# A change to a kernel

A Trainium2 kernel in raw Bass. Each change is traced through the code before it is run; then its result is given, and at the end why.

## The inputs

From the reference program:

~~~python
kernel_name = 'mk_seq_postln_d1_jaxref_r8_f0c93c'
~~~

The reference program's inputs, by name, type and shape:

~~~text
L0_attn_x: float32 [8, 512, 256]
L0_attn_Wq: float32 [16, 256, 16]
L0_attn_bq: float32 [16, 16]
L0_attn_Wk: float32 [16, 256, 16]
L0_attn_bk: float32 [16, 16]
L0_attn_Wv: float32 [16, 256, 16]
L0_attn_bv: float32 [16, 16]
L0_attn_Wo: float32 [256, 256]
L0_attn_bo: float32 [256]
L0_ffn_gate_w: float32 [256, 768]
L0_ffn_up_w: float32 [256, 768]
L0_ffn_down_w: float32 [768, 256]
L0_ffn_gate_scale: float32 [768]
L0_ffn_up_scale: float32 [768]
L0_ffn_down_scale: float32 [256]
~~~

## The kernel

This version passes the check below. Parts that the changes do not touch are left out, as marked.

~~~python
import concourse.bass as bass
from concourse import mybir
from concourse.alu_op_type import AluOpType as ALU
from contextlib import ExitStack
F32 = mybir.dt.float32
F32R = mybir.dt.float32r
BF16 = mybir.dt.bfloat16
FP8 = mybir.dt.float8e4
ACT = mybir.ActivationFunctionType
AX = mybir.AxisListType
def layer(nc, x, xT_in, wq, bq, wk, bk, wv, bv, wo, bo, gate_w, up_w, down_w, gate_s, up_s, down_s, out):
    B, T, C = x.shape
    D = 16
    H = C // D
    HG = 4
    G = H // HG
    P = 128
    TB = T // P
    KC = C // P
    I = gate_w.shape[1]
    IC = I // P
    SCALE = float(D) ** -0.5
    EPS = 1e-5
    NP = 6
    RM, RP = 2, 2 + NP * D
    MG = 5
    RA = RP + -(-P // MG)
    R0 = RP // 32 * 32
    HW = 32
    NCONST = 2
    NLATE = 5
    CONSTS = 8 + 2 * MG
    QC = KC * I // 4
    NQ = 3 * KC * I // QC
    QW = 8 * NQ // 3
    W = B * G
    NU = 10
    NM = 6
    q_scratch = nc.dram_tensor("q_scratch", (H * D, NP, T), BF16, kind="Internal").ap()
    k_scratch = nc.dram_tensor("k_scratch", (H * D, NP, T), BF16, kind="Internal").ap()
    m_scratch = nc.dram_tensor("m_scratch", (G, TB, RM, HG, P), BF16, kind="Internal").ap()
    ctx = ExitStack()
    with ctx:
        def sb(name, shape, dt=F32):
            return ctx.enter_context(nc.sbuf_tensor(name, shape, dt))
        def sem(name):
            return ctx.enter_context(nc.semaphore(name))
        ident = sb("ident", [P, P])
        ident_bf = sb("ident_bf", [P, P], BF16)
        half = sb("half", [P, TB])
# ... lines 51 to 53 left out
        s_gate, s_up = sb("s_gate", [P, IC]), sb("s_up", [P, IC])
        w_gate, w_up = sb("w_gate", [P, KC, I], F32R), sb("w_up", [P, KC, I], F32R)
        w_down = sb("w_down", [P, IC, C], F32R)
# ... lines 57 to 66 left out
        moments2 = sb("moments2", [P, TB, 2])
        veps2, rstd2 = sb("veps2", [P, TB]), sb("rstd2", [P, TB])
# ... lines 69 to 75 left out
        def carve(cols, dt=F32):
            return place[0].enter_context(nc.sbuf_tensor(next(names), [P, cols], dt))[:, :]
# ... lines 78 to 95 left out
        hT_h, hT_l = (carve(2 * KC * T, F32R).rearrange("p (z k t) -> p z k t", z=2, k=KC) for _ in range(2))
        sgate = carve(3 * T).rearrange("p (z t) -> p z t", z=3)
        f_full = carve(3 * T).rearrange("p (z t) -> p z t", z=3)
        f_h, f_l = (carve(2 * IC * T, F32R).rearrange("p (z k t) -> p z k t", z=2, k=IC) for _ in range(2))
        ps = ctx.enter_context(nc.psum_tensor("ps", [P, 8, T], F32))
        MX, TM, YB, MB = 2, 5, 6, 7
        max_bf = ps[:, TM, :].bitcast(BF16)
        row_halves = [ps[0:RM, bank, :].bitcast(BF16) for bank in (0, YB)]
        GATE, UP, DOWN = (2, 3, 0), (4, 5, 1), 6
        LAST = (6, 7, 2, 4)
        resid_v = resid[:, :].rearrange("p (n b c) -> p n b c", n=B, b=TB)
        means_v = means[:, :].rearrange("p (n b) -> p n b", n=B)
        rstd_v = rstd[:, :].rearrange("p (n b) -> p n b", n=B)
        q_in, k_in, bias_in = sem("q_in"), sem("k_in"), sem("bias_in")
        const_in, late_in = sem("const_in"), sem("late_in")
        warm_ready, act_warmed, zeros_loaded = sem("warm_ready"), sem("act_warmed"), sem("zeros_loaded")
        pool_const = sem("pool_const")
        mask_filled, mask_filled_late = sem("mask_filled"), sem("mask_filled_late")
        dve_const = sem("dve_const")
# ... lines 115 to 132 left out
        yT_out = sem("yT_out")
# ... lines 134 to 136 left out
        o_full, o_out = sem("o_full"), sem("o_out")
# ... lines 138 to 141 left out
        hhi_ready, hlo_ready = sem("hhi_ready"), sem("hlo_ready")
        gu_full, sg_ready, f_ready = sem("gu_full"), sem("sg_ready"), sem("f_ready")
        fhi_ready, flo_ready = sem("fhi_ready"), sem("flo_ready")
        down_full, down_out = sem("down_full"), sem("down_out")
        ysum_ready, veps2_ready, rstd2_ready = sem("ysum_ready"), sem("veps2_ready"), sem("rstd2_ready")
        st2_ready, mom2_ready, y_ready = sem("st2_ready"), sem("mom2_ready"), sem("y_ready")
        stored = sem("stored")
        def wait(eng, s, value):
            if value > 0:
                eng.wait_ge(s, value)
        ONES = 1.0019378662109375
        def fill_mask(eng, stack, rows, g):
            return eng.tensor_copy(stack[R0:RA, g:g + 2].rearrange("p g h (b t) -> p (g h b) t", b=TB),
                                   rows[R0:RA, :].unsqueeze(1).to_broadcast([RA - R0, 2 * HG * TB, P]))
        block = ctx.enter_context(nc.Block())
        MAXIMA = ((3, (0, 1)), (2, (0, 1)), (3, (2, 3)), (2, (2, 3)), (1, (0, 1, 2, 3)), (0, (0, 1, 2, 3)))
        def max_cols(u, h):
            i, heads = MAXIMA[u]
            at = (h - heads[0]) * (T if i > 1 else P * (i + 1))
            return MX + 2 * (u % 2) + at // T, at % T
        def prob_cols(j, h):
            return ((h, 0), (HG + h, 0), (2 * HG + h // 2, 2 * P * (h % 2)), (HG + h, 3 * P))[j]
        def groups_done(n, t):
            return NU * (G * n + 2 * t + 2)
        def attention_over(eng):
            for s, count in [(st_full, NU * W), (max_full, NM * W), (pv_done, 2 * W), (mT_full, W),
                             (late_in, 16 * NLATE)]:
                eng.wait_ge(s, count)
            for k in range(4):
                eng.wait_ge(part_stored[k], 48 * B)
                eng.wait_ge(lo_ready[k], B)
                eng.wait_ge(mrow_stored[k], 16 * (B if k else B - 1))
        @block.sync
        def _(sp):
# ... lines 176 to 190 left out
            def load_stack(n, g):
                t = g // 2
                if n:
                    sp.wait_ge(st_full, NU * (G * (n - 1) + g + 1))
                sp.wait_ge(part_stored[2 * t], (n + 1) * 48)
                sp.wait_ge(part_stored[2 * t + 1], (n + 1) * 48)
                rows = slice(64 * g, 64 * g + 64)
                sp.dma_start(q_st[RM:RP, g], q_scratch[rows].rearrange("(h d) a t -> (d a) h t", d=D)).then_inc(stack_loaded[g], 16)
                sp.dma_start(k_st[RM:RP, g], k_scratch[rows].rearrange("(h d) a t -> (d a) h t", d=D)).then_inc(stack_loaded[g], 16)
                if n:
                    sp.dma_start(q_st[0:RM, g], zero_rows[:, :].unsqueeze(1).to_broadcast([RM, HG, T])).then_inc(stack_loaded[g], 16)
            def store_mrow(n, g):
                sp.wait_ge(mT_out, n * G + g + 1)
                sp.dma_start(m_scratch[g].rearrange("i a h p -> (i a h) p"), mrow[0:TB * RM * HG, :]).then_inc(mrow_stored[g], 16)
            def load_mrow(n, g):
                sp.wait_ge(mrow_stored[g], (n + 1 if g else n) * 16)
                sp.dma_start(q_st[0:RM, g].rearrange("a h (i p) -> a h i p", i=TB),
                             m_scratch[g].rearrange("i a h p -> a h i p")).then_inc(mrow_loaded[g], 16)
            def load_xT(n):
                wait(sp, v_full, 2 * (n - 1))
                wait(sp, qk_full, 4 * (n - 1))
                sp.dma_start(xT[:, n % 2], xT_in[n]).then_inc(xT_loaded[n % 2], 16)
            def load_x(n):
                sp.dma_start(resid_v[:, n], x[n].rearrange("(b p) c -> p b c", p=P)).then_inc(x_loaded[n % 2], 16)
            def load_raw(m):
                w, q = ((gate_w, KC), (up_w, KC), (down_w, IC))[m]
                sp.dma_start(w_raw[m][:].rearrange("p (k n) -> p k n", k=q),
                             w.rearrange("(k p) n -> p k n", p=P)).then_inc(w_loaded[m], 16)
# ... lines 219 to 281 left out
        def _(pool):
            pool.memset(mask_q[:], 0.0).then_inc(pool_const, 1)
            pool.memset(mask_k[:], 0.0).then_inc(pool_const, 1)
            pool.memset(ident_bf[:], 0.0).then_inc(pool_const, 1)
            pool.memset(ident[:], 0.0).then_inc(pool_const, 1)
            pool.memset(half[:], -0.5).then_inc(pool_const, 1)
            done = [5]
            def refill(tile, fill, compare, base, pattern, channel):
                pool.wait_ge(pool_const, done[0])
                pool.affine_select(out=tile, in_=tile, compare_op=compare, fill=fill, base=base,
                                   pattern=pattern, channel_multiplier=channel).then_inc(pool_const, 1)
                done[0] += 1
# ... lines 294 to 300 left out
            assert done[0] == CONSTS
            pool.memset(k_st[0:RM, 2:G].rearrange("p g h t -> p (g h t)").bitcast(F32), ONES).then_inc(mask_filled_late, 1)
            def add_bias(n):
                pool.wait_ge(x_loaded[n % 2], (n // 2 + 1) * 16)
                if n == 0:
                    pool.wait_ge(late_in, 16 * NLATE)
                r = resid_v[:, n]
                pool.tensor_tensor(r, r, b_o[:].unsqueeze(1).to_broadcast([P, TB, C]), ALU.add).then_inc(xb_ready, 1)
            def lo_part(n, k):
                pool.wait_ge(mid_ready[k], n + 1)
                pool.tensor_tensor(part[:, k, 2, :], rest[:, k % 2, :], part[:, k, 1, :], ALU.subtract).then_inc(lo_ready[k], 1)
            def mask_units(w, first, last, blocks, pattern):
                pool.wait_ge(exp_done, NU * w + last + 1)
                pool.affine_select(out=blocks, in_=blocks, compare_op=ALU.is_ge, fill=0.0, base=0,
                                   pattern=[*pattern, [1, P]], channel_multiplier=-1).then_inc(masked, 1)
            def take_rstd(n):
                pool.wait_ge(veps_ready, n + 1)
                pool.tensor_tensor(rstd_v[:, n], veps[:], half[:], ALU.pow).then_inc(rstd_ready, 1)
            for n in range(B):
                for g in range(G):
# ... lines 321 to 325 left out
                        add_bias(n)
                    mask_units(w, 4, 7, probs[:, HG:2 * HG, 0:P], [[0, HG]])
                    mask_units(w, 4, 7, probs[:, HG:2 * HG, 3 * P:T], [[0, HG]])
                    mask_units(w, 8, 9, probs[:, 2 * HG:NU, :].rearrange("p u (v t) -> p (u v) t", v=2)[:, :, 0:P], [[0, HG]])
                    if split:
                        lo_part(n + 1, g + 1)
                    if g == 3 and n:
                        take_rstd(n - 1)
            attention_over(pool)
            def f_lo(n, par, ic):
                pool.wait_ge(fhi_ready, n * IC + ic + 1)
                pool.tensor_tensor(f_l[:, par, ic, :], f_full[:, ic % 3, :], f_h[:, par, ic, :].bitcast(F32),
                                   ALU.subtract).then_inc(flo_ready, 1)
            def take_rstd2(n):
                pool.wait_ge(veps2_ready, n + 1)
                pool.tensor_tensor(rstd2[:], veps2[:], half[:], ALU.pow).then_inc(rstd2_ready, 1)
            for ic in range(IC):
                f_lo(0, 0, ic)
                if ic == 4:
                    take_rstd(B - 1)
            for n in range(B):
                if n + 1 < B:
                    for ic in range(IC - 1):
                        f_lo(n + 1, 1 - n % 2, ic)
                take_rstd2(n)
                if n + 1 < B:
                    f_lo(n + 1, 1 - n % 2, IC - 1)
        @block.scalar
        def _(act):
            def hi_part(n, k, bank=MB):
                bias = (b_q if k % 2 == 0 else b_k)[:, k // 2:k // 2 + 1]
                wait(act, part_stored[k], n * 48)
                act.wait_ge(qk_full, n * 4 + k + 1)
                act.activation(part[:, k, 0, :], ps[:, bank, :], ACT.Identity, bias=bias).then_inc(hi_ready, 1)
            def mid_part(n, k, src=None):
                act.wait_ge(rest_ready, n * 4 + k + 1)
                act.activation(part[:, k, 1, :], rest[:, k % 2, :] if src is None else src, ACT.Copy).then_inc(mid_ready[k], 1)
            def empty_mT(w):
                act.wait_ge(mT_full, w + 1)
                v = w - 1
                wait(act, mrow_stored[v % G], (v // G + 1 if v % G else v // G) * 16)
                act.activation(mrow[0:TB * RM * HG, :], max_bf[0:TB * RM * HG, 0:P], ACT.Copy).then_inc(mT_out, 1)
            def empty_ynT(n, c, bank=TM):
                act.wait_ge(ynT_full, n * 2 + c + 1)
                wait(act, o_full, n * 2)
                act.activation(ynT[:, c, :], ps[:, bank, :], ACT.Copy).then_inc(ynT_out, 1)
            def exps(w, u):
                act.wait_ge(st_full, NU * w + u + 1)
                if u == 0:
                    wait(act, pv_done, 2 * (w - 1) + 1)
                if u == HG:
                    wait(act, pv_done, 2 * (w - 1) + 2)
                act.activation(probs[:, u, :], ps[:, u % 2, :], ACT.Exp, scale=SCALE).then_inc(exp_done, 1)
            def empty_y(w):
                act.wait_ge(pv_done, 2 * w + 2)
                wait(act, yt_full, w)
                act.activation(yT, ps[:, YB, :], ACT.Copy).then_inc(yT_out, 1)
            def h_hi(n, par, c, bank):
                act.wait_ge(t_full, n * 2 + c + 1)
                wait(act, gu_full, (n - 1) * IC)
                act.activation(hT_h[:, par, c, :], ps[:, bank, :], ACT.Copy).then_inc(hhi_ready, 1)
            act.dma_start(w_q[:], wq.rearrange("(k p) n -> p k n", p=P)).then_inc(q_in, 16)
            act.dma_start(w_k[:], wk.rearrange("(k p) n -> p k n", p=P)).then_inc(k_in, 16)
# ... lines 389 to 403 left out
            act.wait_ge(rows_full, 1)
            act.activation(q_st[0:RM, 0, 0:2, :].rearrange("a h t -> a (h t)"), row_halves[0], ACT.Copy).then_inc(mT_out, 1)
            for n in range(B):
                for g in range(G):
# ... lines 408 to 435 left out
                    exps(w, 9)
                    if g == 0 and n:
                        empty_ynT(n - 1, 1)
                    if g == 3:
                        empty_ynT(n, 0, MB if last_n else TM)
                    if split:
                        mid_part(n + 1, g + 1)
            empty_y(W - 1)
            attention_over(act)
            def silu(n, ic):
                act.wait_ge(gu_full, n * IC + ic + 1)
                wait(act, f_ready, n * IC + ic - 2)
                act.activation(sgate[:, ic % 3, :], ps[:, GATE[ic % 3], :], ACT.Silu, scale=s_gate[:, ic:ic + 1]).then_inc(sg_ready, 1)
            def f_hi(n, par, ic):
                act.wait_ge(f_ready, n * IC + ic + 1)
                wait(act, down_full, (n - 1) * 2)
                act.activation(f_h[:, par, ic, :], f_full[:, ic % 3, :], ACT.Copy).then_inc(fhi_ready, 1)
            for n in range(B):
                for ic in range(IC):
                    if n == 0 and ic == 2:
                        empty_ynT(B - 1, 1, MB)
                    if n > 0 and n + 1 < B and ic == 4:
                        for c in range(KC):
                            h_hi(n + 1, 1 - n % 2, c, DOWN + c)
                    silu(n, ic)
                    if ic:
                        f_hi(n, n % 2, ic - 1)
                f_hi(n, n % 2, IC - 1)
        @block.vector
        def _(dve):
            dve.memset(zero_rows[:], 0.0).then_inc(dve_const, 1)
            dve.memset(warm[:], 0.0).then_inc(warm_ready, 1)
            dve.memset(k_st[0:RM, 0:2].rearrange("p g h t -> p (g h t)").bitcast(F32), ONES).then_inc(dve_const, 1)
            dve.wait_ge(pool_const, 5 + MG)
            for g in (0, 2):
                fill_mask(dve, q_st, mask_q, g).then_inc(mask_filled, 1)
            def first_rest(k):
                dve.wait_ge(hi_ready, k + 1)
                dve.scalar_tensor_tensor(probs[:, k, :], ps[:, MX + k, :], (b_q, b_k)[k % 2][:, k // 2:k // 2 + 1],
                                         part[:, k, 0, :], ALU.add, ALU.subtract).then_inc(rest_ready, 1)
            def first_lo(k):
                dve.wait_ge(mid_ready[k], 1)
                dve.tensor_tensor(part[:, k, 2, :], probs[:, k, :], part[:, k, 1, :], ALU.subtract).then_inc(lo_ready[k], 1)
            def rest_part(n, k):
                if n > 1 or k > 1:
                    dve.wait_ge(lo_ready[(k + 2) % 4], n if k < 2 else n + 1)
                dve.wait_ge(hi_ready, n * 4 + k + 1)
                dve.scalar_tensor_tensor(rest[:, k % 2, :], ps[:, MB, :], (b_q, b_k)[k % 2][:, k // 2:k // 2 + 1],
                                         part[:, k, 0, :], ALU.add, ALU.subtract).then_inc(rest_ready, 1)
            def quantize(q):
                m, op = q // QW, q % QW
# ... lines 487 to 509 left out
            def first_step(w):
                return 3 * (w - 2) + 3 * max(w + 2 - W, 0)
            def take_max(w, u):
# ... lines 513 to 521 left out
                else:
                    src = ps[:, bank, :].rearrange("p (h t) -> p h t", h=HG)
                dve.tensor_reduce(nmax[:, i, heads[0]:heads[-1] + 1], src, AX.X, ALU.max, negate=True).then_inc(max_taken, 1)
            def split_max(w):
                dve.wait_ge(max_taken, NM * w + NM)
                wait(dve, mT_full, w)
                dve.tensor_copy(mpart[:, :, 0, :], nmax).then_inc(mhi_ready, 1)
                dve.wait_ge(mhi_ready, w + 1)
                dve.tensor_tensor(mpart[:, :, 1, :], nmax, mpart[:, :, 0, :], ALU.subtract).then_inc(mpart_ready, 1)
            def normalize_y(w):
                n, g = w // G, w % G
                y = ps[:, YB, :].rearrange("p (b h w) -> p b h w", b=TB, h=HG)
                dve.wait_ge(yt_full, w + 1)
                wait(dve, yn_ready, w)
                dve.reciprocal(rsum, y[:, :, :, D]).then_inc(sum_ready, 1)
                dve.wait_ge(sum_ready, w + 1)
                wait(dve, ynT_full, n * 2)
                dve.tensor_tensor(yn[:, :, HG * D * g:HG * D * (g + 1)].rearrange("p b (h d) -> p b h d", h=HG),
                                  y[:, :, :, 0:D], rsum.unsqueeze(3).to_broadcast([P, TB, HG, D]), ALU.mult).then_inc(yn_ready, 1)
            def empty_v(n, v, bank=MB):
                dve.wait_ge(v_full, n * 2 + v + 1)
                wait(dve, pv_done, 2 * G * (n - 1))
                dve.tensor_tensor(v_st[:, n % 2, 2 * v:2 * v + 2, :, 0:D],
                                  ps[:, bank, :].rearrange("p (b h d) -> p b h d", b=2, h=H),
                                  b_v[:].rearrange("p (h d) -> p h d", d=D).unsqueeze(1).to_broadcast([P, 2, H, D]),
                                  ALU.add).then_inc(v_out, 1)
            def empty_o(n, v):
                dve.wait_ge(o_full, n * 2 + v + 1)
                dve.wait_ge(xb_ready, n + 1)
                r = resid_v[:, n, 2 * v:2 * v + 2, :]
                dve.tensor_tensor(r, ps[:, MB, :].rearrange("p (b c) -> p b c", b=2), r, ALU.add).then_inc(o_out, 1)
            def take_stats(n, tb):
                dve.wait_ge(o_out, n * 2 + 2)
                if tb == 0:
                    wait(dve, mom_copied, n)
                dve.bn_stats(stats[:, tb, :], resid_v[:, n, tb, :]).then_inc(st1_ready, 1)
            def take_moments(n):
                dve.wait_ge(st1_ready, (n + 1) * TB)
                for tb in range(TB):
                    dve.bn_aggr(moments[:, tb, :], stats[:, tb, :]).then_inc(mom_ready, 1)
                wait(dve, rstd_ready, n)
                dve.wait_ge(mom_ready, (n + 1) * TB)
                dve.tensor_scalar(veps[:], moments[:, :, 1], EPS, None, ALU.add).then_inc(veps_ready, 1)
                dve.tensor_copy(means_v[:, n], moments[:, :, 0]).then_inc(mom_copied, 1)
            def norm_in(n):
                dve.wait_ge(rstd_ready, n + 1)
                dve.wait_ge(mom_copied, n + 1)
                for tb in range(TB):
                    r = resid_v[:, n, tb, :]
                    dve.tensor_scalar(r, r, means_v[:, n, tb:tb + 1], rstd_v[:, n, tb:tb + 1],
                                      ALU.subtract, ALU.mult).then_inc(h_ready, 1)
            def h_lo(n, par, c, bank):
                dve.wait_ge(hhi_ready, n * 2 + c + 1)
                dve.tensor_tensor(hT_l[:, par, c, :], ps[:, bank, :], hT_h[:, par, c, :].bitcast(F32), ALU.subtract).then_inc(hlo_ready, 1)
            for k in (0, 2):
                first_rest(k)
# ... lines 578 to 596 left out
            for n in range(B):
                for g in range(G):
# ... lines 599 to 640 left out
                    if more:
                        take_max(w + 2, 4)
                        take_max(w + 2, 5)
                        split_max(w + 2)
                    else:
                        for q in range(3):
                            quantize(first_step(w) + 3 + q)
                    if last_n and g == 1:
                        norm_in(0)
                        norm_in(1)
            normalize_y(W - 1)
            attention_over(dve)
            def fuse(n, ic):
                dve.wait_ge(sg_ready, n * IC + ic + 1)
                wait(dve, flo_ready, n * IC + ic - 2)
                dve.scalar_tensor_tensor(f_full[:, ic % 3, :], ps[:, UP[ic % 3], :], s_up[:, ic:ic + 1],
                                         sgate[:, ic % 3, :], ALU.mult, ALU.mult).then_inc(f_ready, 1)
            def sum_out(n, v):
                dve.wait_ge(down_full, n * 2 + v + 1)
                if v == 0:
                    wait(dve, y_ready, n * TB)
                y = y_sum[:, 2 * v:2 * v + 2]
                if n + 1 < B:
                    down_v = ps[:, DOWN + v, :].rearrange("p (b c) -> p b c", b=2)
                else:
                    down_v = ps[:, LAST[2 * v]:LAST[2 * v + 1] + 1:LAST[2 * v + 1] - LAST[2 * v], 0:C]
                dve.tensor_tensor(y, down_v,
                                  s_down[:].unsqueeze(1).to_broadcast([P, 2, C]), ALU.mult).then_inc(down_out, 1)
                dve.wait_ge(down_out, n * 2 + v + 1)
                dve.tensor_tensor(y, y, resid_v[:, n, 2 * v:2 * v + 2], ALU.add).then_inc(ysum_ready, 1)
            def out_stats(n, v):
                wait(dve, mom2_ready, n * TB)
                dve.wait_ge(ysum_ready, n * 2 + v + 1)
                for tb in (2 * v, 2 * v + 1):
                    dve.bn_stats(stats[:, tb, :], y_sum[:, tb, :]).then_inc(st2_ready, 1)
            def out_moments(n):
                dve.wait_ge(st2_ready, (n + 1) * TB)
                for tb in range(TB):
                    dve.bn_aggr(moments2[:, tb, :], stats[:, tb, :]).then_inc(mom2_ready, 1)
                dve.wait_ge(mom2_ready, (n + 1) * TB)
                dve.tensor_scalar(veps2[:], moments2[:, :, 1], EPS, None, ALU.add).then_inc(veps2_ready, 1)
            def norm_out(n):
                dve.wait_ge(rstd2_ready, n + 1)
                wait(dve, stored, n * 16)
                for tb in range(TB):
                    dve.tensor_scalar(y_out[:, tb, :], y_sum[:, tb, :], moments2[:, tb, 0:1], rstd2[:, tb:tb + 1],
                                      ALU.subtract, ALU.mult).then_inc(y_ready, 1)
            for ic in range(IC):
                fuse(0, ic)
                if ic in (2, 3):
                    empty_o(B - 1, ic - 2)
                if ic == 4:
                    for tb in range(TB):
                        take_stats(B - 1, tb)
                    take_moments(B - 1)
            for n in range(B):
                par, nxt, nxt2 = n % 2, n + 1 < B, n + 2 < B
                if nxt:
                    fuse(n + 1, 0)
                if n:
                    norm_out(n - 1)
                if nxt:
                    fuse(n + 1, 1)
                if nxt2:
                    norm_in(n + 2)
                if nxt:
                    fuse(n + 1, 2)
                sum_out(n, 0)
                if not nxt:
                    out_stats(n, 0)
                sum_out(n, 1)
                if nxt:
                    fuse(n + 1, 3)
                if nxt2:
                    for c in range(KC):
                        h_lo(n + 2, par, c, DOWN + c)
                if nxt:
                    out_stats(n, 0)
                    out_stats(n, 1)
                    fuse(n + 1, 4)
                    out_moments(n)
                    fuse(n + 1, 5)
                else:
                    out_stats(n, 1)
                    out_moments(n)
                    norm_out(n)
        @block.tensor
        def _(pe):
            OUT = {"qk": (rest_ready, 4), "v": (v_out, 2), "ynT": (ynT_out, 2), "o": (o_out, 2), "hT": (hlo_ready, 2)}
            last = [None]
            def take_bank(n, kind, idx):
                if last[0] is not None:
                    ln, lkind, lidx = last[0]
                    s_out, per = OUT[lkind]
                    pe.wait_ge(s_out, ln * per + lidx + 1)
                last[0] = (n, kind, idx)
            def halves(half):
                return range(2) if half is None else (half,)
            def project_qk(n, k, half=None, bank=MB):
                if not half:
                    if bank == MB:
                        take_bank(n, "qk", k)
                    pe.wait_ge(xT_loaded[n % 2], (n // 2 + 1) * 16)
                wt, t = (w_q, w_k)[k % 2], k // 2
                for c in halves(half):
                    m = pe.matmul(ps[:, bank, :], wt[:, c, P * t:P * t + P], xT[:, n % 2, c, :], start=c == 0, stop=c == KC - 1)
                if half != 0:
                    m.then_inc(qk_full, 1)
            def project(half, v, xs, weights, full_sem, bank=MB):
                for q in halves(half):
                    tb = 2 * v + q
                    for c in range(KC):
                        m = pe.matmul(ps[:, bank, C * q:C * q + C], xs[:, c, P * tb:P * tb + P], weights[:, c, :],
                                      start=c == 0, stop=c == KC - 1)
                if half != 0:
                    m.then_inc(full_sem, 1)
            def project_v(n, v, half=None, bank=MB):
                if not half and bank == MB:
                    take_bank(n, "v", v)
                project(half, v, xT[:, n % 2], w_v, v_full, bank)
            def transpose_max(w):
                pe.wait_ge(mpart_ready, w + 1)
                if w >= G and w % G in (1, 2):
                    pe.wait_ge(ynT_out, 2 * (w // G - 1) + w % G)
                pe.transpose(max_bf[0:TB * RM * HG, 0:P], mpart.rearrange("p i a h -> p (i a h)"), ident_bf[:]).then_inc(mT_full, 1)
            def first_rows():
                pe.wait_ge(mpart_ready, 1)
                for v in range(2):
                    for h in range(2):
                        for i in range(TB):
                            m = pe.transpose(row_halves[v][:, T * h + P * i:T * h + P * i + P], mpart[:, i, :, 2 * v + h], ident_bf[:])
                    m.then_inc(mT_full if v else rows_full, 1)
            def transpose_y(w):
                pe.wait_ge(yT_out, w + 1)
                for tb in range(TB):
                    m = pe.transpose(ps[:, YB, P * tb:P * tb + P], yT[:, P * tb:P * tb + P], ident[:])
                m.then_inc(yt_full, 1)
            def transpose_yn(n, c, w=None):
                if w is None:
                    take_bank(n, "ynT", c)
                else:
                    pe.wait_ge(max_taken, NM * min(w + 2, W - 1) + 4)
                pe.wait_ge(yn_ready, n * 4 + 2 * c + 2)
                for tb in range(TB):
                    m = pe.transpose(ps[:, MB if w is None else TM, P * tb:P * tb + P], yn[:, tb, P * c:P * c + P], ident[:])
                m.then_inc(ynT_full, 1)
            def project_o(n, v, half=None):
                if not half:
                    take_bank(n, "o", v)
                    if n == 0:
                        pe.wait_ge(late_in, 16 * NLATE)
                    pe.wait_ge(ynT_out, n * 2 + 1)
                for q in range(2):
                    tb = 2 * v + q
                    for c in range(KC):
                        if half is None or half == (0 if (q, c) == (0, 0) else 1):
                            if c == 1:
                                pe.wait_ge(ynT_out, (n + 1) * 2)
                            m = pe.matmul(ps[:, MB, C * q:C * q + C], ynT[:, c, P * tb:P * tb + P], w_o[:, c, :],
                                          start=c == 0, stop=c == KC - 1)
                if half != 0:
                    m.then_inc(o_full, 1)
# ... lines 803 to 819 left out
            def scores(w, u):
# ... lines 821 to 824 left out
                elif u == 0:
                    pe.wait_ge(mrow_loaded[g], (w // G + 1 if g else w // G) * 16)
                wait(pe, exp_done, NU * w + u - 1)
                if u < HG:
# ... lines 829 to 837 left out
            def attend(w, j):
                g = w % G
                for h in range(HG):
                    u, c0 = prob_cols(j, h)
                    m = pe.matmul(ps[HW * h:HW * h + HW, YB, P * j:T], v_st[:, (w // G) % 2, j, HG * g + h, :],
                                  probs[:, u, c0:c0 + T - P * j], start=j == 0, stop=j == TB - 1)
                return m
            def attend_first(w):
                pe.wait_ge(masked, 4 * w + 1)
                wait(pe, yn_ready, w)
                pe.wait_ge(v_out, 2 * (w // G) + 2)
                attend(w, 0).then_inc(pv_done, 1)
            def attend_rest(w):
                pe.wait_ge(masked, 4 * w + 4)
                attend(w, 1)
                attend(w, 2)
                attend(w, 3).then_inc(pv_done, 1)
            def transpose_h(n, c, bank):
                for tb in range(TB):
                    m = pe.transpose(ps[:, bank, P * tb:P * tb + P], resid_v[:, n, tb, P * c:P * c + P], ident[:])
                m.then_inc(t_full, 1)
            def first_hT(n, c):
                take_bank(n, "hT", c)
                pe.wait_ge(h_ready, (n + 1) * TB)
                transpose_h(n, c, MB)
            def keep_warm(count):
                for _ in range(count):
                    pe.matmul(ps[:, 1, :], warm[:, 0:P], warm[:], start=True, stop=True)
# ... lines 866 to 882 left out
            for u in range(NM):
                scores_max(0, u)
                if u:
                    keep_warm(2)
            def work(n, g, i, half):
                if n + 1 < B and g in (0, 2):
                    project_qk(n + 1, g + i, half)
                elif n and g == 1:
                    project_o(n - 1, i, half)
                elif n + 1 < B and g == 3:
                    project_v(n + 1, i, half)
                elif n + 1 == B and g > 1 and half == 0:
                    first_hT(g - 2, i)
# ... lines 896 to 907 left out
            for n in range(B):
                for g in range(G):
# ... lines 910 to 945 left out
                    if g == 3:
                        transpose_yn(n, 0, w if n + 1 < B else None)
                    if more:
                        scores_max(w + 2, 5)
            attend_rest(W - 1)
            pe.wait_ge(quant, 8 * NQ)
            pe.wait_ge(exp_done, NU * W)
            pe.wait_ge(max_taken, NM * W)
            def make_hT(n):
                pe.wait_ge(h_ready, (n + 1) * TB)
                wait(pe, down_out, (n - 1) * 2)
                for c in range(KC):
                    transpose_h(n, c, DOWN + c)
            def gate_up(n, par, ic):
                if ic == 0:
                    pe.wait_ge(hlo_ready, (n + 1) * 2)
                wait(pe, f_ready, n * IC + ic - 2)
                for wt, bank in ((w_gate, GATE[ic % 3]), (w_up, UP[ic % 3])):
                    for c in range(KC):
                        for hT in (hT_h, hT_l):
                            m = pe.matmul(ps[:, bank, :], wt[:, c, P * ic:P * ic + P], hT[:, par, c, :],
                                          start=c == 0 and hT is hT_h, stop=c == KC - 1 and hT is hT_l)
                m.then_inc(gu_full, 1)
            def down(n, par, nxt):
                wait(pe, down_out, n * 2)
                pe.wait_ge(hlo_ready, (n + 2) * 2 if nxt else B * 2)
                def one(tb, ic, o):
                    for f in (f_h, f_l):
                        m = pe.matmul(o, f[:, par, ic, P * tb:P * tb + P], w_down[:, ic, :],
                                      start=ic == 0 and f is f_h, stop=ic == IC - 1 and f is f_l)
                    return m
                if nxt:
                    for tb in range(TB):
                        for ic in range(IC):
                            if tb == 0:
                                pe.wait_ge(flo_ready, n * IC + ic + 1)
                            m = one(tb, ic, ps[:, DOWN + tb // 2, C * (tb % 2):C * (tb % 2) + C])
                        if tb % 2:
                            m.then_inc(down_full, 1)
                else:
                    for ic in range(IC):
                        pe.wait_ge(flo_ready, n * IC + ic + 1)
                        for tb in range(TB):
                            if tb < 2 or ic > 3:
                                m = one(tb, ic, ps[:, LAST[tb], 0:C])
                            elif ic == 3:
                                for i in range(ic + 1):
                                    one(tb, i, ps[:, LAST[tb], 0:C])
                            if tb % 2 and ic == IC - 1:
                                m.then_inc(down_full, 1)
            gate_up(0, 0, 0)
            transpose_y(W - 1)
            gate_up(0, 0, 1)
            transpose_yn(B - 1, 1)
            gate_up(0, 0, 2)
            project_o(B - 1, 0)
            gate_up(0, 0, 3)
            project_o(B - 1, 1)
            gate_up(0, 0, 4)
            gate_up(0, 0, 5)
            pe.wait_ge(yT_out, W)
            pe.wait_ge(o_out, B * 2)
            for n in range(B):
                par, nxt, nxt2 = n % 2, n + 1 < B, n + 2 < B
                if nxt:
                    for ic in range(3):
                        gate_up(n + 1, 1 - par, ic)
                down(n, par, nxt)
                if nxt:
                    gate_up(n + 1, 1 - par, 3)
                if nxt2:
                    make_hT(n + 2)
                if nxt:
                    gate_up(n + 1, 1 - par, 4)
                    gate_up(n + 1, 1 - par, 5)
def kernel(**inputs):
    import numpy as np
    import concourse.bacc as bacc
    from concourse import mybir as mb
    from concourse.bass_utils import run_bass_kernel_spmd as run
    a = {n[3:]: np.ascontiguousarray(v) for n, v in inputs.items()}
    for n in ("attn_Wq", "attn_Wk", "attn_Wv"):
        a[n] = np.ascontiguousarray(a[n].transpose(1, 0, 2)).reshape(a[n].shape[1], -1)
    for n in ("attn_bq", "attn_bk", "attn_bv"):
        a[n] = a[n].reshape(-1)
    for n in ("attn_bq", "attn_bk", "ffn_gate_scale", "ffn_up_scale"):
        a[n] = np.ascontiguousarray(a[n].reshape(-1, 128).T)
    b, t, c = a["attn_x"].shape
    a["attn_xT"] = np.ascontiguousarray(a["attn_x"].reshape(b, t, c // 128, 128).transpose(0, 3, 2, 1))
    nc = bacc.Bacc("TRN2", target_bir_lowering=False, num_devices=1)
    names = ["attn_x", "attn_xT", "attn_Wq", "attn_bq", "attn_Wk", "attn_bk", "attn_Wv", "attn_bv", "attn_Wo", "attn_bo",
             "ffn_gate_w", "ffn_up_w", "ffn_down_w", "ffn_gate_scale", "ffn_up_scale", "ffn_down_scale"]
    args = [nc.dram_tensor("in_" + n, a[n].shape, mb.dt.from_np(a[n].dtype), kind="ExternalInput").ap() for n in names]
    out = nc.dram_tensor("out", a["attn_x"].shape, mb.dt.float32, kind="ExternalOutput").ap()
    layer(nc, *args, out)
    r = run(nc, [{"in_" + n: a[n] for n in names}], core_ids=[0])
    return r.results[0]["out"]
~~~

## The check

Each version is built for the chip and then run in the instruction-level simulator with its race detector on. The run must end, and the outputs must be finite and agree with the reference within bounds. A version can fail by a data race, a semaphore race, a deadlock, NaN or inf, wrong values, a read of memory that it has not written, or a refusal by the build. The simulator fills memory that was never written with NaN and refuses most reads of bytes that still belong to an earlier tile.

## Change 1, to the kernel above

~~~diff
--- before.py
+++ after.py
@@ -102,7 +102,7 @@
         max_bf = ps[:, TM, :].bitcast(BF16)
         row_halves = [ps[0:RM, bank, :].bitcast(BF16) for bank in (0, YB)]
         GATE, UP, DOWN = (2, 3, 0), (4, 5, 1), 6
-        LAST = (6, 7, 2, 4)
+        LAST = (2, 7)
         resid_v = resid[:, :].rearrange("p (n b c) -> p n b c", n=B, b=TB)
         means_v = means[:, :].rearrange("p (n b) -> p n b", n=B)
         rstd_v = rstd[:, :].rearrange("p (n b) -> p n b", n=B)
@@ -153,6 +153,9 @@
         def fill_mask(eng, stack, rows, g):
             return eng.tensor_copy(stack[R0:RA, g:g + 2].rearrange("p g h (b t) -> p (g h b) t", b=TB),
                                    rows[R0:RA, :].unsqueeze(1).to_broadcast([RA - R0, 2 * HG * TB, P]))
+        WIDTH = [T] * (B - 1) + [T // 2]
+        def chunk(n, j):
+            return j % IC, slice(T // 2 * (j // IC), T // 2 * (j // IC) + T // 2) if n == B - 1 else slice(0, T)
         block = ctx.enter_context(nc.Block())
         MAXIMA = ((3, (0, 1)), (2, (0, 1)), (3, (2, 3)), (2, (2, 3)), (1, (0, 1, 2, 3)), (0, (0, 1, 2, 3)))
         def max_cols(u, h):
@@ -332,24 +335,27 @@
                     if g == 3 and n:
                         take_rstd(n - 1)
             attention_over(pool)
-            def f_lo(n, par, ic):
-                pool.wait_ge(fhi_ready, n * IC + ic + 1)
-                pool.tensor_tensor(f_l[:, par, ic, :], f_full[:, ic % 3, :], f_h[:, par, ic, :].bitcast(F32),
+            def f_lo(n, j):
+                ic, cols = chunk(n, j)
+                pool.wait_ge(fhi_ready, n * IC + j + 1)
+                pool.tensor_tensor(f_l[:, n % 2, ic, cols], f_full[:, j % 3, 0:WIDTH[n]], f_h[:, n % 2, ic, cols].bitcast(F32),
                                    ALU.subtract).then_inc(flo_ready, 1)
-            def take_rstd2(n):
-                pool.wait_ge(veps2_ready, n + 1)
-                pool.tensor_tensor(rstd2[:], veps2[:], half[:], ALU.pow).then_inc(rstd2_ready, 1)
+            def take_rstd2(n, tbs=slice(0, TB)):
+                pool.wait_ge(veps2_ready, n + 1 + (1 if tbs.start else 0))
+                pool.tensor_tensor(rstd2[:, tbs], veps2[:, tbs], half[:, tbs], ALU.pow).then_inc(rstd2_ready, 1)
             for ic in range(IC):
-                f_lo(0, 0, ic)
+                f_lo(0, ic)
                 if ic == 4:
                     take_rstd(B - 1)
-            for n in range(B):
-                if n + 1 < B:
-                    for ic in range(IC - 1):
-                        f_lo(n + 1, 1 - n % 2, ic)
+            for n in range(B - 1):
+                for ic in range(IC - 1):
+                    f_lo(n + 1, ic)
                 take_rstd2(n)
-                if n + 1 < B:
-                    f_lo(n + 1, 1 - n % 2, IC - 1)
+                f_lo(n + 1, IC - 1)
+            for j in range(IC, 2 * IC):
+                f_lo(B - 1, j)
+            for v in range(2):
+                take_rstd2(B - 1, slice(2 * v, 2 * v + 2))
         @block.scalar
         def _(act):
             def hi_part(n, k, bank=MB):
@@ -442,16 +448,19 @@
                         mid_part(n + 1, g + 1)
             empty_y(W - 1)
             attention_over(act)
-            def silu(n, ic):
-                act.wait_ge(gu_full, n * IC + ic + 1)
-                wait(act, f_ready, n * IC + ic - 2)
-                act.activation(sgate[:, ic % 3, :], ps[:, GATE[ic % 3], :], ACT.Silu, scale=s_gate[:, ic:ic + 1]).then_inc(sg_ready, 1)
-            def f_hi(n, par, ic):
-                act.wait_ge(f_ready, n * IC + ic + 1)
+            def silu(n, j):
+                ic, _ = chunk(n, j)
+                act.wait_ge(gu_full, n * IC + j + 1)
+                wait(act, f_ready, n * IC + j - 2)
+                act.activation(sgate[:, j % 3, 0:WIDTH[n]], ps[:, GATE[j % 3], 0:WIDTH[n]], ACT.Silu,
+                               scale=s_gate[:, ic:ic + 1]).then_inc(sg_ready, 1)
+            def f_hi(n, j):
+                ic, cols = chunk(n, j)
+                act.wait_ge(f_ready, n * IC + j + 1)
                 wait(act, down_full, (n - 1) * 2)
-                act.activation(f_h[:, par, ic, :], f_full[:, ic % 3, :], ACT.Copy).then_inc(fhi_ready, 1)
+                act.activation(f_h[:, n % 2, ic, cols], f_full[:, j % 3, 0:WIDTH[n]], ACT.Copy).then_inc(fhi_ready, 1)
             for n in range(B):
-                for ic in range(IC):
+                for ic in range(IC if n + 1 < B else 2 * IC):
                     if n == 0 and ic == 2:
                         empty_ynT(B - 1, 1, MB)
                     if n > 0 and n + 1 < B and ic == 4:
@@ -459,8 +468,8 @@
                             h_hi(n + 1, 1 - n % 2, c, DOWN + c)
                     silu(n, ic)
                     if ic:
-                        f_hi(n, n % 2, ic - 1)
-                f_hi(n, n % 2, IC - 1)
+                        f_hi(n, ic - 1)
+                f_hi(n, ic)
         @block.vector
         def _(dve):
             dve.memset(zero_rows[:], 0.0).then_inc(dve_const, 1)
@@ -650,20 +659,21 @@
                         norm_in(1)
             normalize_y(W - 1)
             attention_over(dve)
-            def fuse(n, ic):
-                dve.wait_ge(sg_ready, n * IC + ic + 1)
-                wait(dve, flo_ready, n * IC + ic - 2)
-                dve.scalar_tensor_tensor(f_full[:, ic % 3, :], ps[:, UP[ic % 3], :], s_up[:, ic:ic + 1],
-                                         sgate[:, ic % 3, :], ALU.mult, ALU.mult).then_inc(f_ready, 1)
+            def fuse(n, j):
+                ic, _ = chunk(n, j)
+                dve.wait_ge(sg_ready, n * IC + j + 1)
+                wait(dve, flo_ready, n * IC + j - 2)
+                dve.scalar_tensor_tensor(f_full[:, j % 3, 0:WIDTH[n]], ps[:, UP[j % 3], 0:WIDTH[n]], s_up[:, ic:ic + 1],
+                                         sgate[:, j % 3, 0:WIDTH[n]], ALU.mult, ALU.mult).then_inc(f_ready, 1)
             def sum_out(n, v):
                 dve.wait_ge(down_full, n * 2 + v + 1)
                 if v == 0:
                     wait(dve, y_ready, n * TB)
                 y = y_sum[:, 2 * v:2 * v + 2]
-                if n + 1 < B:
+                if n + 1 < B or v == 0:
                     down_v = ps[:, DOWN + v, :].rearrange("p (b c) -> p b c", b=2)
                 else:
-                    down_v = ps[:, LAST[2 * v]:LAST[2 * v + 1] + 1:LAST[2 * v + 1] - LAST[2 * v], 0:C]
+                    down_v = ps[:, LAST[0]:LAST[1] + 1:LAST[1] - LAST[0], 0:C]
                 dve.tensor_tensor(y, down_v,
                                   s_down[:].unsqueeze(1).to_broadcast([P, 2, C]), ALU.mult).then_inc(down_out, 1)
                 dve.wait_ge(down_out, n * 2 + v + 1)
@@ -673,16 +683,17 @@
                 dve.wait_ge(ysum_ready, n * 2 + v + 1)
                 for tb in (2 * v, 2 * v + 1):
                     dve.bn_stats(stats[:, tb, :], y_sum[:, tb, :]).then_inc(st2_ready, 1)
-            def out_moments(n):
-                dve.wait_ge(st2_ready, (n + 1) * TB)
-                for tb in range(TB):
+            def out_moments(n, tbs=range(TB)):
+                dve.wait_ge(st2_ready, n * TB + tbs[-1] + 1)
+                for tb in tbs:
                     dve.bn_aggr(moments2[:, tb, :], stats[:, tb, :]).then_inc(mom2_ready, 1)
-                dve.wait_ge(mom2_ready, (n + 1) * TB)
-                dve.tensor_scalar(veps2[:], moments2[:, :, 1], EPS, None, ALU.add).then_inc(veps2_ready, 1)
-            def norm_out(n):
-                dve.wait_ge(rstd2_ready, n + 1)
+                dve.wait_ge(mom2_ready, n * TB + tbs[-1] + 1)
+                part_b = slice(tbs[0], tbs[-1] + 1)
+                dve.tensor_scalar(veps2[:, part_b], moments2[:, part_b, 1], EPS, None, ALU.add).then_inc(veps2_ready, 1)
+            def norm_out(n, tbs=range(TB)):
+                dve.wait_ge(rstd2_ready, n + 1 + (1 if tbs[0] else 0))
                 wait(dve, stored, n * 16)
-                for tb in range(TB):
+                for tb in tbs:
                     dve.tensor_scalar(y_out[:, tb, :], y_sum[:, tb, :], moments2[:, tb, 0:1], rstd2[:, tb:tb + 1],
                                       ALU.subtract, ALU.mult).then_inc(y_ready, 1)
             for ic in range(IC):
@@ -693,37 +704,40 @@
                     for tb in range(TB):
                         take_stats(B - 1, tb)
                     take_moments(B - 1)
-            for n in range(B):
-                par, nxt, nxt2 = n % 2, n + 1 < B, n + 2 < B
-                if nxt:
-                    fuse(n + 1, 0)
+            for n in range(B - 1):
+                par, nxt2 = n % 2, n + 2 < B
+                fuse(n + 1, 0)
                 if n:
                     norm_out(n - 1)
-                if nxt:
-                    fuse(n + 1, 1)
+                fuse(n + 1, 1)
                 if nxt2:
                     norm_in(n + 2)
-                if nxt:
-                    fuse(n + 1, 2)
+                fuse(n + 1, 2)
                 sum_out(n, 0)
-                if not nxt:
-                    out_stats(n, 0)
                 sum_out(n, 1)
-                if nxt:
-                    fuse(n + 1, 3)
+                fuse(n + 1, 3)
                 if nxt2:
                     for c in range(KC):
                         h_lo(n + 2, par, c, DOWN + c)
-                if nxt:
-                    out_stats(n, 0)
-                    out_stats(n, 1)
-                    fuse(n + 1, 4)
-                    out_moments(n)
-                    fuse(n + 1, 5)
-                else:
-                    out_stats(n, 1)
-                    out_moments(n)
-                    norm_out(n)
+                out_stats(n, 0)
+                out_stats(n, 1)
+                fuse(n + 1, 4)
+                out_moments(n)
+                fuse(n + 1, 5)
+            for j in range(IC, IC + 3):
+                fuse(B - 1, j)
+            norm_out(B - 2)
+            sum_out(B - 1, 0)
+            fuse(B - 1, IC + 3)
+            fuse(B - 1, IC + 4)
+            out_stats(B - 1, 0)
+            fuse(B - 1, IC + 5)
+            out_moments(B - 1, range(0, 2))
+            sum_out(B - 1, 1)
+            out_stats(B - 1, 1)
+            out_moments(B - 1, range(2, TB))
+            norm_out(B - 1, range(0, 2))
+            norm_out(B - 1, range(2, TB))
         @block.tensor
         def _(pe):
             OUT = {"qk": (rest_ready, 4), "v": (v_out, 2), "ynT": (ynT_out, 2), "o": (o_out, 2), "hT": (hlo_ready, 2)}
@@ -956,14 +970,15 @@
                 wait(pe, down_out, (n - 1) * 2)
                 for c in range(KC):
                     transpose_h(n, c, DOWN + c)
-            def gate_up(n, par, ic):
-                if ic == 0:
+            def gate_up(n, j):
+                ic, cols = chunk(n, j)
+                if j == 0:
                     pe.wait_ge(hlo_ready, (n + 1) * 2)
-                wait(pe, f_ready, n * IC + ic - 2)
-                for wt, bank in ((w_gate, GATE[ic % 3]), (w_up, UP[ic % 3])):
+                wait(pe, f_ready, n * IC + j - 2)
+                for wt, bank in ((w_gate, GATE[j % 3]), (w_up, UP[j % 3])):
                     for c in range(KC):
                         for hT in (hT_h, hT_l):
-                            m = pe.matmul(ps[:, bank, :], wt[:, c, P * ic:P * ic + P], hT[:, par, c, :],
+                            m = pe.matmul(ps[:, bank, 0:WIDTH[n]], wt[:, c, P * ic:P * ic + P], hT[:, n % 2, c, cols],
                                           start=c == 0 and hT is hT_h, stop=c == KC - 1 and hT is hT_l)
                 m.then_inc(gu_full, 1)
             def down(n, par, nxt):
@@ -974,50 +989,52 @@
                         m = pe.matmul(o, f[:, par, ic, P * tb:P * tb + P], w_down[:, ic, :],
                                       start=ic == 0 and f is f_h, stop=ic == IC - 1 and f is f_l)
                     return m
-                if nxt:
-                    for tb in range(TB):
-                        for ic in range(IC):
-                            if tb == 0:
-                                pe.wait_ge(flo_ready, n * IC + ic + 1)
-                            m = one(tb, ic, ps[:, DOWN + tb // 2, C * (tb % 2):C * (tb % 2) + C])
-                        if tb % 2:
-                            m.then_inc(down_full, 1)
-                else:
+                for tb in range(TB if nxt else 2):
                     for ic in range(IC):
-                        pe.wait_ge(flo_ready, n * IC + ic + 1)
-                        for tb in range(TB):
-                            if tb < 2 or ic > 3:
-                                m = one(tb, ic, ps[:, LAST[tb], 0:C])
-                            elif ic == 3:
-                                for i in range(ic + 1):
-                                    one(tb, i, ps[:, LAST[tb], 0:C])
-                            if tb % 2 and ic == IC - 1:
-                                m.then_inc(down_full, 1)
-            gate_up(0, 0, 0)
+                        if tb == 0:
+                            pe.wait_ge(flo_ready, n * IC + ic + 1)
+                        m = one(tb, ic, ps[:, DOWN + tb // 2, C * (tb % 2):C * (tb % 2) + C])
+                    if tb % 2:
+                        m.then_inc(down_full, 1)
+            def last_down():
+                n = B - 1
+                pe.wait_ge(f_ready, n * IC + IC + 4)
+                pe.wait_ge(down_out, n * 2)
+                for ic in range(IC):
+                    pe.wait_ge(flo_ready, n * IC + IC + ic + 1)
+                    for tb in (2, 3):
+                        for f in (f_h, f_l):
+                            m = pe.matmul(ps[:, LAST[tb - 2], 0:C], f[:, n % 2, ic, P * tb:P * tb + P], w_down[:, ic, :],
+                                          start=ic == 0 and f is f_h, stop=ic == IC - 1 and f is f_l)
+                m.then_inc(down_full, 1)
+            gate_up(0, 0)
             transpose_y(W - 1)
-            gate_up(0, 0, 1)
+            gate_up(0, 1)
             transpose_yn(B - 1, 1)
-            gate_up(0, 0, 2)
+            gate_up(0, 2)
             project_o(B - 1, 0)
-            gate_up(0, 0, 3)
+            gate_up(0, 3)
             project_o(B - 1, 1)
-            gate_up(0, 0, 4)
-            gate_up(0, 0, 5)
+            gate_up(0, 4)
+            gate_up(0, 5)
             pe.wait_ge(yT_out, W)
             pe.wait_ge(o_out, B * 2)
-            for n in range(B):
-                par, nxt, nxt2 = n % 2, n + 1 < B, n + 2 < B
-                if nxt:
-                    for ic in range(3):
-                        gate_up(n + 1, 1 - par, ic)
-                down(n, par, nxt)
-                if nxt:
-                    gate_up(n + 1, 1 - par, 3)
+            for n in range(B - 1):
+                par, nxt2 = n % 2, n + 2 < B
+                for ic in range(3):
+                    gate_up(n + 1, ic)
+                down(n, par, True)
+                gate_up(n + 1, 3)
                 if nxt2:
                     make_hT(n + 2)
-                if nxt:
-                    gate_up(n + 1, 1 - par, 4)
-                    gate_up(n + 1, 1 - par, 5)
+                gate_up(n + 1, 4)
+                gate_up(n + 1, 5)
+            for j in range(IC, IC + 3):
+                gate_up(B - 1, j)
+            down(B - 1, (B - 1) % 2, False)
+            for j in range(IC + 3, 2 * IC):
+                gate_up(B - 1, j)
+            last_down()
 def kernel(**inputs):
     import numpy as np
     import concourse.bacc as bacc
~~~

### Trace

1. Hunks in order, with T=512, TB=4, C=256, KC=2, IC=6 as the shapes imply and B kept symbolic.
 - `LAST` becomes (2, 7), two banks.
 - `WIDTH` and `chunk` are new: the last batch is worked in 12 chunks of 256 tokens.
 - Pool: `f_lo` takes a chunk index, `take_rstd2` takes a slice of blocks; the tail is rearranged.
 - Scalar: `silu`, `f_hi` take chunks; the last batch runs 12.
 - Vector: `fuse`, `sum_out`, `out_moments`, `norm_out` are altered; the last iteration is unrolled.
 - Tensor: `gate_up` takes chunks; `down` covers blocks 0 and 1 for the last batch; `last_down` covers 2 and 3 in banks 2 and 7.

2. Does `chunk` parse as intended? `return j % IC, slice(...) if n == B - 1 else slice(0, T)` is a tuple whose second member is the conditional. j=0 gives (0, 0:256), j=5 gives (5, 0:256), j=6 gives (0, 256:512), j=11 gives (5, 256:512). For other n, j is below 6 and the slice is 0:512. `WIDTH[B-1]`=256 matches every last-batch slice. Scales use `ic`, weights use `P * ic`, and slots use `j % 3`. Six is a multiple of 3, so the rotation is unbroken at batch edges and at j=6.

3. Ring reuse. `silu(B-1, j)` writes `sgate[:, j % 3, ...]` after `f_ready` reaches n*IC+j-2, which says fuse j-3 is done. At j=0 this is the previous batch's chunk 3, the same slot. `fuse` waits `flo_ready` at n*IC+j-2, so `f_lo` j-3 has read the slot, and `f_lo` itself waited for `f_hi` j-3. `gate_up` j waits for fuse j-3, whose `sg_ready` wait implies silu j-3; GATE and UP banks are therefore read out. At j=6: bank 2 was last used by j=3, and the wait is n*IC+4. Closed.

4. Operands of `gate_up`: `ps[:, bank, 0:256]` is 1 KiB in one bank, and the moving slice is `hT[:, n % 2, c, cols]`, 256 columns. The four matmuls share one group with a single start. `hlo_ready` is waited for at j=0 only; is the second half's hT ready? `h_lo` writes all 512 columns for each c, so the count (n+1)*2 covers both halves. No later `h_hi` or `h_lo` exists, because `n + 1 < B` gates the former and `nxt2` the latter.

5. f buffers: `f_hi(B-1, 6)` writes columns 256:512 while `down(B-1)` may read blocks 0 and 1, columns 0:256. These bytes are disjoint. The earlier reader of the same parity is down(B-3); `wait(act, down_full, (n - 1) * 2)` is (B-2)*2, the end of batches 0..B-3. `f_l` inherits that through `fhi_ready`. Every column of both halves is written by the 12 chunks before use.

6. `down(B-1, ..., False)`: the loop runs tb=0,1 with bank 6 columns 0:256 and 256:512. Block 0 waits for `flo_ready` n*IC+1 to +6, and block 1 uses the same six. Its start clears bits of the whole bank, but block 0's group has ended, and the Trainium skill's PSUM page says only bits are cleared, not data. Bank 6 was last read by `sum_out(B-2, 0)`, covered by `down_out` at n*2. The increment at tb=1 takes `down_full` to 2(B-1)+1, the value `sum_out(B-1, 0)` awaits; it reads `DOWN + 0`, bank 6.

7. `last_down`: bank 2 is GATE[0], last filled by j=9. Is silu 9's read over before the write? The wait is `f_ready` n*IC+IC+4 = n*IC+10, meaning fuse j=9, and that follows silu 9. Chunks 10 and 11 use banks 3, 5 and 0, 1, so their readers do not meet bank 2. Bank 7 was last read by `sum_out(B-2, 1)`, covered by `down_out` n*2. The two groups interleave, but sit in different banks, so neither start clears the other's bits. `flo_ready` values n*IC+7 to +12 match chunks 6..11. `down_full` becomes 2B.

8. `sum_out(B-1, 1)` reads `ps[:, 2:8:5, 0:C]`, which is banks 2 and 7, in order blocks 2, 3, after `down_full` 2B. Shape [128, 2, 256] matches `y_sum[:, 2:4]`. One PSUM input and one SBUF input is legal on VectorE.

9. Counts for the split statistics. `veps2_ready` is B-1 after batch B-2, then B and B+1. `take_rstd2(B-1, 0:2)` waits for B, since start 0 is falsy; slice 2:4 waits for B+1. `rstd2_ready` follows as B and B+1, and `norm_out` waits for B with tbs[0]=0 and B+1 with tbs[0]=2. `out_moments` waits for `st2_ready` n*4+2 then n*4+4, and `mom2_ready` likewise. Each is raised by one engine in order, so no other increment can meet them.

10. Could moments2, veps2 or rstd2 be overwritten early? `norm_out(B-2)` now comes later, but before `sum_out(B-1, 0)`, where `wait(dve, y_ready, n * TB)` at (B-1)*4 requires all its writes complete. That also covers y_sum and all rstd2 reads. veps2's Pool read for B-2 ended before `rstd2_ready` B-1, waited for in `norm_out(B-2)`. The second veps2 write is columns 2:4 while Pool may read 0:2. stats 0,1 and 2,3 are rewritten after `mom2_ready` n*TB. Closed.

11. Queue deadlock, last batch. Vector: fuse 6,7,8, norm_out(B-2), sum 0, fuse 9,10, stats, fuse 11, moments, sum 1. Fuse 8 needs f_lo 5, which Pool runs after `take_rstd2(B-2)`; that needs `out_moments(B-2)`, placed before fuse 5. Sum 0 needs PE's down, behind gate_up 8, which needs fuse 5. Fuse 9 needs gate_up 9, behind down, whose waits are all met. ACT's silu 11 follows f_hi 9, needing fuse 9. Pool's f_lo 11 needs fuse 11, issued before any wait on the last rstd2. last_down needs f_lo 11; sum 1 comes after, and both norm_out halves come last. No cycle appears.

12. Middle batches: Vector, Tensor and Pool keep the former order for n up to B-2; `h_hi` at ic=4 is unchanged. ACT's `f_hi(n, ic)` after the loop uses ic=5, or 11 for the last, so each chunk gets one `f_hi`.

13. Output: `norm_out(B-1, ...)` waits for `stored` (B-1)*16 before writing y_out. `y_ready` still rises four times per batch, in block order. The store lines are left out and not altered; their count of `y_ready` is not contradicted.

14. Numerics: the same products are summed over ic and h/l parts, only in other column groupings, and every block's mean and variance remain its own. The riskiest new access is the write of bank 2 in `last_down`, closed by `pe.wait_ge(f_ready, n * IC + IC + 4)`. No fault was found in the printed lines, so the forecast is a pass.

Verdict before the run: it passes the check (chance of passing: 93 in 100).

### Result

The version passed the check. It also gave the right result on a Trainium2 chip.

## Why change 1 passed

A near version deadlocked:

~~~text
DeadlockException: Deadlock detected!
simulate(): machine quiescent with 55 timeline(s) still parked — deadlock:
  core 0 I-1057: parked on SemWait { wait: SyncWait { sync_type: semaphore, id: 182, ant_name: Some("fhi_ready"), wait_mode: sem_ge_imm, wait_value: Some(1), wait_reg: None }, receive_overhead_ns: 35 }
  core 0 I-2318: parked on SemWait { wait: SyncWait { sync_type: semaphore, id: 179, ant_name: Some("gu_full"), wait_mode: sem_ge_imm, wait_value: Some(1), wait_reg: None }, receive_overhead_ns: 8 }
[cut]
~~~

From that version to this one:

~~~diff
--- before.py
+++ after.py
@@ -1008,4 +1008,16 @@
                                           start=ic == 0 and f is f_h, stop=ic == IC - 1 and f is f_l)
                 m.then_inc(down_full, 1)
+            gate_up(0, 0)
+            transpose_y(W - 1)
+            gate_up(0, 1)
+            transpose_yn(B - 1, 1)
+            gate_up(0, 2)
+            project_o(B - 1, 0)
+            gate_up(0, 3)
+            project_o(B - 1, 1)
+            gate_up(0, 4)
+            gate_up(0, 5)
+            pe.wait_ge(yT_out, W)
+            pe.wait_ge(o_out, B * 2)
             for n in range(B - 1):
                 par, nxt2 = n % 2, n + 2 < B
~~~

The start of the FFN pipeline could most easily have broken. The rewrite replaces `gate_up(0, 0, 0)` to `gate_up(0, 0, 5)` and must keep those calls, with the attention tail between them, ahead of `for n in range(B - 1):`. That loop only issues `gate_up(n + 1, ...)`, so batch 0 has no other producer.

The near version lacks this block. Its tensor queue then reaches `gate_up(1, 0)`, whose `wait(pe, f_ready, n * IC + j - 2)` asks for 4. No `fuse(0, j)` can supply that: `fuse` needs `silu`, and `silu(0, 0)` needs `gu_full` 1. The message shows that wait parked, and `fhi_ready` 1 with it, likely Pool's `f_lo(0, 0)`. Without `transpose_y(W - 1)`, `normalize_y(W - 1)` also lacks `yt_full` W, so the vector queue likely stops earlier still; the cut message does not show it.

Here `gate_up(0, 0)` comes first. Its `f_ready` value is -2, which `wait` skips, and it raises `gu_full` to 1. The rule is in the code: a semaphore wait needs an increment that can be issued without it.

In the new tail, `pe.wait_ge(f_ready, n * IC + IC + 4)` guards bank 2, and `sum_out(B - 1, 0)` follows `norm_out(B - 2)`. Removing either is not run.

The trace in hindsight. The forecast was right. Steps 7, 9, 10 and 11 decided it: bank 2 freed at `f_ready` n*IC+10, split counts B and B+1, and a last-batch order without a cycle.

The gap is the prologue. Step 11 traces only the last batch and step 12 the middle ones, so batch 0's `gate_up(0, 0)` and the calls after it, where the near version deadlocked, were never followed.

Step 13 rests on left-out store lines. The pass settles that their `y_ready` waits fit the new order in the simulator; the chip result was also right.

To carry over. When a software-pipelined loop is rewritten so that it issues only work for n + 1, check that each engine's batch 0 prologue is still issued before it, and that its first wait needs nothing from the loop.
